# A change to a kernel

A Trainium2 kernel in Tile. Each change is traced through the code before it is run; then its result is given, and at the end why.

## The inputs

From the reference program:

~~~python
kernel_name = 'mk_gnn_preln_d2_gnn_r8_747c07'
~~~

The reference program's inputs, by name, type and shape:

~~~text
x: float32 [12500, 64]
src: int32 [200000]
dst: int32 [200000]
edge_attr_64: float32 [200000, 64]
L0_gnn_W_l: float32 [64, 256]
L0_gnn_b_l: float32 [256]
L0_gnn_W_r: float32 [64, 256]
L0_gnn_b_r: float32 [256]
L0_gnn_W_e: float32 [64, 256]
L0_gnn_att: float32 [4, 64]
L0_gnn_bias: float32 [64]
L0_gnn_gamma: float32 [64]
L0_gnn_beta: float32 [64]
L1_gnn_w_l: float32 [64, 64]
L1_gnn_w_r: float32 [64, 64]
L1_gnn_b: float32 [64]
~~~

## The kernel

This version passes the check below. Parts that the changes do not touch are left out, as marked.

~~~python
from contextlib import ExitStack
import numpy as np
import concourse.bass as bass
import concourse.tile as tile
from concourse import mybir
from concourse._compat import with_exitstack
F32 = mybir.dt.float32
F16 = mybir.dt.float16
F32R = mybir.dt.float32r
BF = mybir.dt.bfloat16
I32 = mybir.dt.int32
AF = mybir.ActivationFunctionType
ALU = mybir.AluOpType
AX = mybir.AxisListType
ENG = mybir.EngineType
PSUM = bass.MemoryType.PSUM
DRAM = bass.MemoryType.DRAM
W = 32
J = 3
EG = 128 * J
SG = 4
B = 8
F = 64
H = 4
D = H * F
C_EA, C_H, XW = 5, 69, 134
CL = 18
CW = 65 + CL
BIG = float(2.0 ** 100)
SLACK = 64
LN_EPS = 1e-5
BN_EPS = 1e-5
SM_EPS = 1e-16
DW = 12
DT_ = 10
DE = 128 * DT_
DENSE = 0.45
LEAD = 6
RING = 24
BUDGET = 1600
def plan(N, E):
    NB = N // 128 + 1
    NG = -(-E // EG)
    lo, hi = [], []
    for g in range(NG):
        nom = (g * EG * N) // E
        lo.append(max(0, min(nom - SLACK, NB * 128 - W)))
        hi.append(max(0, min(nom + SLACK, NB * 128 - W)))
    return NB, NG, lo, hi
def plan1(N, E):
    NB, NG, _, _ = plan(N, E)
    ng = min(NG, -(-int(NG * (1 - DENSE)) // SG) * SG)
    e0 = ng * EG
    nb = max(0, -(-(E - e0) // DE))
    lo, hi = [], []
    for k in range(nb):
        nom = ((e0 + k * DE) * N) // E
        lo.append(max(0, min(nom - SLACK, NB * 128)))
        hi.append(max(0, min(nom + SLACK, NB * 128)))
    return ng, nb, lo, hi
@with_exitstack
def gnn_kernel(ctx, tc, N, E, x_in, src_in, dst_in, dstp_in, dstn_in, base_in, lohi_in, srcd_in, dstd_in, strd_in, strp_in, based_in,
# ... lines 63 to 65 left out
    NB, NG, LO, HI = plan(N, E)
    NG1, ND, DLO, DHI = plan1(N, E)
    NTD = ND * DT_
    NDP = based_in.shape[1]
    NA = max(NB * DW, 128)
    NP = NB * 128
    NT = NG * J
    NGP = base_in.shape[1]
    SP = [ENG.SP]
    const = ctx.enter_context(tc.tile_pool(name="const", bufs=1))
    res = ctx.enter_context(tc.tile_pool(name="res", bufs=1))
    dram = ctx.enter_context(tc.tile_pool(name="dram", bufs=1, space=DRAM))
    first = ExitStack()
    TH = dram.tile([NP, F], F32, name="TH")
    TH1 = dram.tile([NP, F], F32, name="TH1")
    XR = dram.tile([NP, 3, D], BF, name="XR")
    TAB = [dram.tile([NP, H * CW], F32, name=f"TAB{i}") for i in range(2)]
    SAB = [dram.tile([NP, F], F32, name=f"SAB{i}") for i in range(2)]
    SDB = [dram.tile([NP + 128, F], F32, name=f"SDB{i}") for i in range(2)]
    DT = dram.tile([NT, 128], BF, name="DT")
    FT = dram.tile([2, NT, 128], BF, name="FT")
    cst = const.tile([128, 547], F32, name="cst")
# ... lines 88 to 93 left out
    identb = const.tile([128, 128], BF, name="identb")
    nc.vector.tensor_copy(identb[:], ident[:])
    ones = const.tile([128, 128], F32, name="ones")
    nc.vector.memset(ones[:], 1.0)
    onesb = const.tile([96, 128], BF, name="onesb")
    nc.vector.memset(onesb[:], 1.0)
    srcs = res.tile([128, NT], I32, name="srcs")
    nc.sync.dma_start(srcs[:], src_in)
    base_i = res.tile([1, NGP], I32, name="base_i")
    delta = res.tile([128, NG, J], BF, name="delta")
    last = res.tile([128, NG, J], BF, name="last")
    wcat = const.tile([128, D], F32, name="wcat")
    nc.scalar.dma_start(wcat[:], wcat_in)
    wl2 = const.tile([128, 2, F], F32, name="wl2")
    nc.scalar.dma_start(wl2[:], wl2_in)
    wr = const.tile([66, D], F32, name="wr")
    nc.scalar.dma_start(wr[:], wr_in)
    attz = const.tile([128, 2, 47], F32, name="attz")
    nc.scalar.dma_start(attz[:], attz_in)
    w1 = const.tile([128, F], F32, name="w1")
    nc.scalar.dma_start(w1[:], w1_in)
    b1b = const.tile([128, F], F32, name="b1b")
    nc.scalar.dma_start(b1b[:], b1_in.partition_broadcast(128))
    gbb = const.tile([128, 2, F], F32, name="gbb")
    nc.scalar.dma_start(gbb[:], gb_in.partition_broadcast(128))
    tmp = ctx.enter_context(ExitStack())
    tp = tmp.enter_context(tc.tile_pool(name="tmp", bufs=1))
    wec = tp.tile([128, D], F32, name="wec")
    nc.scalar.dma_start(wec[:], wec_in)
    whi = const.tile([128, D], F32R, name="whi")
    nc.vector.tensor_copy(whi[:], wec[:])
    wlo = const.tile([128, D], F32R, name="wlo")
    nc.vector.tensor_tensor(wlo[:], wec[:], whi[:], ALU.subtract)
    boutb = tp.tile([128, 5, F], F32, name="boutb")
    nc.scalar.dma_start(boutb[:], bout_in.partition_broadcast(128))
    browb = tp.tile([128, 2, D], F32, name="browb")
    nc.scalar.dma_start(browb[:], brow_in.partition_broadcast(128))
    bself = tp.tile([128, D], F32, name="bself")
    nc.vector.tensor_tensor(bself[:], browb[:, 0], browb[:, 1], ALU.add)
    def parts(row, n, name):
        p = const.tile([96, n], BF, name=name)
        nc.vector.memset(p[:], 0.0)
        r = tp.tile([1, n], F32, name=name + "_r")
        nc.vector.tensor_copy(r[:], row)
        for q in range(3):
            nc.vector.tensor_copy(p[32 * q:32 * q + 1, :], r[:])
            if q < 2:
                nc.vector.tensor_tensor(r[:], r[:], p[32 * q:32 * q + 1, :], ALU.subtract)
        return p
    bparts = parts(bself[0:1], D, "bparts")
    wself = const.tile([128, D], F32, name="wself")
    nc.vector.tensor_copy(wself[64:128], wcat[64:128])
    nc.vector.tensor_tensor(wself[0:64], wcat[0:64], wr[0:64], ALU.add)
    bout = tp.tile([128, F], F32, name="bout")
# ... lines 148 to 151 left out
    zero = const.tile([128, H * CW], F32, name="zero")
    nc.vector.memset(zero[:], 0.0)
    h0 = res.tile([128, NB, F], F32, name="h0")
    out0 = res.tile([128, NB, F], F32, name="out0")
    rdeg = res.tile([128, NB], F32, name="rdeg")
    h1 = h0
    if ND:
        based_i = res.tile([1, NDP], I32, name="based_i")
        dval = res.tile([128, NTD], F32, name="dval")
        dpos = res.tile([128, NTD], F32, name="dpos")
        dplc = res.tile([DT_ * DW, ND], F32, name="dplc")
    flag = res.tile([1, 2], I32, name="flag")
    def bank(pool, tag, dt=F32):
        n = 512 if dt == F32 else 1024
        return pool.tile([128, n], dt, name=tag, tag=tag)
    halves = {}
    def half():
        if halves.get("of") is not psm:
            halves.update(of=psm, bank=bank(psm, "misc"), n=0)
        halves["n"] += 1
        n = 256 * (halves["n"] % 2)
        return halves["bank"][:, n:n + 256]
    def turn(out_, in_, idn):
        nc.tensor.transpose(out_, in_, idn)
    early = ExitStack()
    psm = early.enter_context(tc.tile_pool(name="psm0", bufs=2, space=PSUM))
    with tc.tile_pool(name="pre", bufs=1) as pre:
        bi = pre.tile([1, NGP], I32, name="bi")
        nc.sync.dma_start(bi[:], base_in)
        lohi = pre.tile([1, 2, NGP], F32, name="lohi")
        nc.sync.dma_start(lohi[:], lohi_in)
        di = pre.tile([128, NT], I32, name="di")
        nc.sync.dma_start(di[:], dst_in)
        bf = pre.tile([1, NGP], F32, name="bf")
# ... lines 186 to 189 left out
        df = pre.tile([128, NG, J], F32, name="df")
# ... lines 191 to 200 left out
        bad = pre.tile([1, 4], F32, name="bad")
        cnt = pre.tile([128, 1], F32, name="cnt")
        ff = pre.tile([128, 2, NT], BF, name="ff")
        dn = pre.tile([128, NT], I32, name="dn")
        nc.sync.dma_start(dn[:], dstp_in)
        dq_ = pre.tile([128, NT], F32, name="dq_")
        nc.vector.tensor_tensor(dq_[:], di[:], dn[:], ALU.subtract)
        nc.vector.tensor_scalar(ff[:, 0], dq_[:], -BIG, None, ALU.mult)
        ok = pre.tile([128, NT], F32, name="ok")
# ... lines 210 to 213 left out
        dn2 = pre.tile([128, NT], I32, name="dn2")
# ... lines 215 to 218 left out
        for c in range(0, NT, 128):
# ... lines 220 to 223 left out
            dts = pre.tile([128, 3, 128], BF, name="dts", bufs=3)
# ... lines 225 to 233 left out
        if NG > 2:
            dd = pre.tile([1, NGP], F32, name="dd")
# ... lines 236 to 239 left out
        if ND:
            def add_bad(v):
                nc.vector.tensor_tensor(bad[:, 0:1], bad[:, 0:1], v, ALU.add)
            def inside(v, n, m, top):
                t = pre.tile([128, m], F32, name="in_t")
                nc.vector.tensor_scalar(t[:n], v, 0.0, None, ALU.is_ge)
                nc.vector.scalar_tensor_tensor(t[:n], v, float(top), t[:n], ALU.is_lt, ALU.mult, accum_out=cnt[:n])
                pc = bank(psm, "misc")
                nc.tensor.matmul(pc[0:1, 0:1], cnt[:n], ones[:n, 0:1], start=True, stop=True)
                nc.vector.tensor_scalar(bad[:, 1:2], pc[0:1, 0:1], float(n * m), None, ALU.is_lt)
                add_bad(bad[:, 1:2])
            bdi = pre.tile([1, NDP], I32, name="bdi")
            nc.sync.dma_start(bdi[:], based_in)
            lhd = pre.tile([1, 2, NDP], F32, name="lhd")
            nc.sync.dma_start(lhd[:], lohid_in)
            bdf = pre.tile([1, NDP], F32, name="bdf")
            nc.vector.tensor_copy(bdf[:], bdi[:])
            nc.vector.tensor_tensor(bdf[:], bdf[:], lhd[:, 0], ALU.max)
            nc.vector.tensor_tensor(bdf[:], bdf[:], lhd[:, 1], ALU.min)
            nc.vector.tensor_copy(based_i[:], bdf[:])
            if ND > 2:
                db2 = pre.tile([1, NDP], F32, name="db2")
                nc.vector.tensor_tensor(db2[:, :ND - 2], bdf[:, 2:ND], bdf[:, :ND - 2], ALU.subtract)
                nc.vector.tensor_scalar(db2[:, :ND - 2], db2[:, :ND - 2], 128.0, None, ALU.is_lt, op1=ALU.add,
                                        accum_out=bad[:, 1:2])
                add_bad(bad[:, 1:2])
            sdi = pre.tile([128, NTD], I32, name="sdi")
            nc.sync.dma_start(sdi[:], srcd_in)
            ddi = pre.tile([128, NTD], I32, name="ddi")
            nc.sync.dma_start(ddi[:], dstd_in)
            tdi = pre.tile([128, NTD], I32, name="tdi")
            nc.sync.dma_start(tdi[:], strd_in.partition_broadcast(128))
            tpi = pre.tile([DT_ * DW, ND], I32, name="tpi")
            nc.sync.dma_start(tpi[:], strp_in)
            q = pre.tile([128, NTD], I32, name="dq")
# ... lines 275 to 278 left out
            d1 = pre.tile([128, NTD], F32, name="d1")
            d2 = pre.tile([128, NTD], F32, name="d2")
            nc.vector.tensor_copy(d1[:], ddi[:])
            nc.vector.tensor_copy(d2[:], tdi[:])
            nc.vector.tensor_tensor(d1[:], d1[:], d2[:], ALU.subtract)
            inside(d1[:], 128, NTD, DW)
            nc.vector.scalar_tensor_tensor(dval[:], dval[:], float(DW), d1[:], ALU.mult, ALU.add)
            pb = bank(psm, "misc")
            nc.tensor.matmul(pb[:DT_ * DW, :ND], ones[0:1, :DT_ * DW], bdf[:, :ND], start=True, stop=True)
            nc.vector.tensor_copy(dplc[:], tpi[:])
            nc.vector.tensor_tensor(dplc[:], dplc[:], pb[:DT_ * DW, :ND], ALU.subtract)
            nc.vector.tensor_scalar(dplc[:], dplc[:], cst[:DT_ * DW, 418:419], None, ALU.add)
            inside(dplc[:], DT_ * DW, ND, 128)
# ... lines 292 to 295 left out
    def norm(wk, xv, hv, nb):
        s = wk.tile([128, nb], F32, name="ln_s")
        nc.vector.tensor_reduce(s[:], xv, AX.X, ALU.add)
        nc.vector.tensor_scalar(s[:], s[:], 1.0 / F, None, ALU.mult)
        xc = wk.tile([128, nb, F], F32, name="ln_xc")
        nc.vector.tensor_tensor(xc[:], xv, s[:].unsqueeze(2).to_broadcast([128, nb, F]), ALU.subtract)
        sq = wk.tile([128, nb, F], F32, name="ln_sq")
        nc.scalar.activation(sq[:], xc[:], AF.Square)
        v = wk.tile([128, nb], F32, name="ln_v")
# ... lines 305 to 310 left out
    CH = 14
    with tc.tile_pool(name="ln", bufs=2) as wk:
        for c in range(0, NB, CH):
            nb = min(CH, NB - c)
            xc = wk.tile([128, CH, F], F32, name="xc", bufs=4)
            nc.sync.dma_start(xc[:, :nb, :], x_in.rearrange("(b p) f -> p b f", p=128)[:, c:c + nb, :])
            hv = h0[:, c:c + nb, :]
            norm(wk, xc[:, :nb, :], hv, nb)
            nc.sync.dma_start(TH.rearrange("(b p) w -> p b w", p=128)[:, c:c + nb, :], hv)
    def bc(ap, n):
        a = [list(q) for q in ap.ap]
        return bass.AP(ap.tensor, ap.offset, [a[0], [0, n]] + a[1:])
    neu = zero[:]
    z64 = zero[:, :64]
    def init0(c, n):
        for i in range(2):
            nc.sync.dma_start(TAB[i].rearrange("(b p) w -> p b w", p=128)[:, c:c + n, :], bc(neu, n))
    def init1(c, n):
        for i in range(2):
            nc.scalar.dma_start(SAB[i].rearrange("(b p) w -> p b w", p=128)[:, c:c + n, :], bc(z64, n))
    early.close()
    ps = first.enter_context(tc.tile_pool(name="ps", bufs=1, space=PSUM))
    psy = first.enter_context(tc.tile_pool(name="psy", bufs=2, space=PSUM))
    psm = first.enter_context(tc.tile_pool(name="psm", bufs=1, space=PSUM))
    hts = [const.tile([66, 128], F32, name=f"hts{i}") for i in range(2)]
    for t in hts:
        nc.vector.memset(t[:], 1.0)
    def xr_block(wk, b):
        yield 0, 0
        pt = half()
        turn(pt[:64, :128], h0[:, b, :], ident[:])
        ht = hts[b % 2]
        nc.scalar.copy(ht[0:64, :], pt[:64, :128])
        yield 335, 2
        px = half()
        nc.tensor.matmul(px[:, :D], ht[:], wr[:], start=True, stop=True)
        xr = wk.tile([128, 3, D], BF, name="xr")
        rr = wk.tile([128, D], F32, name="rr")
        nc.scalar.copy(xr[:, 0, :], px[:, :D])
        nc.vector.tensor_tensor(rr[:], px[:, :D], xr[:, 0, :], ALU.subtract)
        yield 335, 2
        nc.scalar.copy(xr[:, 1, :], rr[:])
        nc.vector.tensor_tensor(xr[:, 2, :], rr[:], xr[:, 1, :], ALU.subtract)
        nc.sync.dma_start(XR[b * 128:(b + 1) * 128], xr[:])
    class Group:
        pass
    def att_load(wk, g, dtb, base):
        s = Group()
        s.g, s.gx, s.base, s.dtb = g, gx[:, g % RING], base, dtb
        s.xrw = wk.tile([96, D], BF, name="xrw", bufs=6)
        nc.sync.dma_start(s.xrw[:], XR[bass.ds(base, W)].rearrange("n q c -> q n c"))
        return s
    def att_hot(wk, pair):
        q, n = pair[0].g % SG, len(pair)
        oh = wk.tile([96, 2 * EG], BF, name="oh", bufs=3)
        nc.vector.tensor_scalar(oh[:, :n * EG], pair[0].dtb[:, q * EG:(q + n) * EG], nrow[:96], None, ALU.is_equal)
        for k, s in enumerate(pair):
            s.oh = oh[:, k * EG:(k + 1) * EG]
    def att_turn_x(wk, s):
        px = bank(ps, "xt")
        for j in range(J):
            turn(px[:, 128 * j:128 * (j + 1)], s.gx[:, j, C_EA:C_EA + 128], ident[:])
        s.xh = wk.tile([128, EG], F32R, name="xh", bufs=3)
        nc.scalar.copy(s.xh[:], px[:, :EG])
        s.xl = wk.tile([128, EG], F32R, name="xl", bufs=3)
        nc.vector.tensor_tensor(s.xl[:], px[:, :EG], s.xh[:], ALU.subtract)
    def att_lin(wk, s):
        py = psy.tile([128, 2, 512], F32, name="y", tag="y")
        for hf in range(2):
            nc.tensor.matmul(py[:, hf, :EG], s.xrw[:, 128 * hf:128 * (hf + 1)], s.oh, start=True, stop=False)
            for k, (w, x) in enumerate(((whi, s.xh), (wlo, s.xh), (whi, s.xl))):
                nc.tensor.matmul(py[:, hf, :EG], w[:, 128 * hf:128 * (hf + 1)], x[:], start=False, stop=(k == 2))
        t = wk.tile([128, 2, EG], F32, name="t", bufs=2)
        nc.scalar.mul(t[:], py[:, :, :EG], 0.2)
        s.lr = wk.tile([128, 2, EG], F32, name="lr", bufs=3)
        nc.vector.tensor_tensor(s.lr[:], py[:, :, :EG], t[:], ALU.max)
    def att_score(pair, S, k, end):
        for hf in range(2):
            for u in range(2):
                c = 32 * (2 * u + hf)
                nc.tensor.matmul(S[c:c + 32, :EG], attz[:, hf, 15 - k:47 - k], pair[min(u, len(pair) - 1)].lr[:, hf, :],
                                 start=(k == 0), stop=end)
    def soft_copy(wk, t):
        t.s = wk.tile([128, EG], F32, name="s", bufs=1)
        nc.scalar.copy(t.s[:], t.S[:, :EG])
    def soft_scan(wk, t):
        t.f = wk.tile([128, EG], F32, name="f", bufs=1)
        nc.vector.tensor_tensor_scan(t.f[:], t.fl[:, 0], t.s[:], -BIG, ALU.add, ALU.max)
        t.m = wk.tile([128, EG], F32, name="m", bufs=1)
        nc.vector.tensor_tensor_scan(t.m[:, ::-1], t.fl[:, 1, ::-1], t.f[:, ::-1], -BIG, ALU.add, ALU.max)
        nc.vector.tensor_tensor(t.s[:], t.s[:], t.m[:], ALU.subtract)
    def soft_turn_m(wk, t):
        pm = bank(ps, "o")
        for j in range(J):
            turn(pm[:, 128 * j:128 * (j + 1)], t.m[:, 128 * j:128 * (j + 1)], ident[:])
        nk = (t.n + 1) // 2
        t.mt = wk.tile([128, J, 2, B // 2, H], F32, name="mt")
        nc.scalar.copy(t.mt.rearrange("p j u k h -> p (j u) h k")[:, :, :, :nk],
                       pm[:, :EG].rearrange("p (c h k) -> p c h k", h=H, k=16)[:, :, :, :nk])
    def soft_max_out(t):
        for u in range(min(2, t.n)):
            nk = (t.n - u + 1) // 2
            g = t.g0 + u
            for j in range(J):
                nc.vector.tensor_tensor(
                    gx[:, g % RING:g % RING + 2 * nk - 1:2, j, 0:H], t.mt[:, j, u, :nk],
                    last[:, g:g + 2 * nk - 1:2, j].unsqueeze(2).to_broadcast([128, nk, H]), ALU.mult)
    def soft_exp(wk, t):
        nc.scalar.activation(t.f[:], t.s[:], AF.Exp)
    def soft_turn_e(wk, t):
        pe = bank(ps, "o")
        for j in range(J):
            turn(pe[:, 128 * j:128 * (j + 1)], t.f[:, 128 * j:128 * (j + 1)], ident[:])
        nk = (t.n + 1) // 2
        t.et = wk.tile([128, B // 2, J * 2 * H], F32, name="et")
        nc.scalar.copy(t.et[:, :nk].rearrange("p k c -> p c k"),
                       pe[:, :EG].rearrange("p (c k) -> p c k", k=16)[:, :, :nk])
    def att_weigh(wk, t, k):
        g, n = t.g0 + 2 * k, min(2, t.n - 2 * k)
        a = Group()
        a.g, a.n = g, n
        a.s0 = wk.tile([128, J, 2, W], F32, name="s0")
# ... lines 433 to 437 left out
        a.wg = wk.tile([128, J * 2, H, W], F32, name="wg", bufs=2)
# ... lines 439 to 442 left out
    def att_sum(wk, a, sts):
        po = bank(ps, "o")
        for u in range(a.n):
            x = gx[:, (a.g + u) % RING]
            for j in range(J):
                for h in range(H):
                    nc.tensor.matmul(po[32 * h:32 * h + W, CW * u + 65:CW * (u + 1)], a.s0[:, j, u],
                                     x[:, j, CL * h:CL * (h + 1)], start=(j == 0), stop=(j == J - 1))
            for j in range(J):
                nc.tensor.matmul(po[:, CW * u:CW * u + 65], a.wg[:, 2 * j + u].rearrange("p h n -> p (h n)"),
                                 x[:, j, C_H:XW], start=(j == 0), stop=(j == J - 1))
        o = wk.tile([128, 2, CW], F32, name="o", bufs=4)
        nc.scalar.copy(o[:, :a.n].rearrange("p u c -> p (u c)"), po[:, :CW * a.n])
        for u in range(a.n):
            g = a.g + u
            nc.sync.dma_start(TAB[g % 2][bass.ds(sts[g].base, W)].rearrange("n (h c) -> h n c", h=H), o[:, u])
    def att_node(wk, hb, tabs, ob, rdb):
        yield 0, 4
        G = wk.tile([128, 2, H, CW], F32, name="G", bufs=4)
        for i in range(2):
            nc.sync.dma_start(G[:, i].rearrange("p h c -> p (h c)"), tabs[i])
        yield 450, 4
        ls = wk.tile([128, H * CL], F32, name="ls")
        hx = wk.tile([128, 128], F32, name="hx", bufs=3)
        nc.vector.tensor_tensor(ls.rearrange("p (h c) -> p h c", h=H), G[:, 0, :, 65:CW], G[:, 1, :, 65:CW], ALU.add)
        nc.vector.tensor_scalar(rdb, ls[:, 4:5], 1.0, None, ALU.max)
        nc.vector.reciprocal(rdb, rdb)
        nc.vector.tensor_scalar(hx[:, 64:128], ls[:, C_EA:C_H], rdb, None, ALU.mult)
        nc.scalar.copy(hx[:, 0:64], hb)
        yield 0, 2
        pt = half()
        turn(pt[:, :128], hx[:], ident[:])
        hxt = wk.tile([128, 128], F32, name="hxt")
        nc.scalar.copy(hxt[:], pt[:, :128])
        yield 335, 2
        py = half()
        for hf in range(2):
            c = slice(128 * hf, 128 * (hf + 1))
            nc.tensor.matmul(py[:, c], bparts[:, c], onesb[:], start=True, stop=False)
            nc.tensor.matmul(py[:, c], wself[:, c], hxt[:], start=False, stop=True)
        t = wk.tile([128, D], F32, name="yt")
        nc.scalar.mul(t[:], py[:, :D], 0.2)
        nc.vector.tensor_tensor(t[:], py[:, :D], t[:], ALU.max)
        yield 300, 2
        pn = half()
        for hf in range(2):
            nc.tensor.matmul(pn[:, 2 * hf:2 * hf + 2], t[:, 128 * hf:128 * (hf + 1)], attz[:, hf, 15:47:16],
                             start=True, stop=True)
        w = wk.tile([128, 3, H], F32, name="w", bufs=3)
        nc.vector.tensor_scalar(w[:, 0:2], G[:, :, :, 64], 0.5, -BIG, ALU.is_lt, ALU.mult)
        nc.vector.tensor_tensor(w[:, 0:2], w[:, 0:2], G[:, :, 0, 65:69], ALU.add)
        nc.vector.tensor_copy(w[:, 2], pn[:, 0:H])
        nm = wk.tile([128, H], F32, name="nm")
        nc.vector.tensor_reduce(nm[:], w.rearrange("p i h -> p h i"), AX.X, ALU.max)
        nc.vector.tensor_tensor(w[:], w[:], nm[:].unsqueeze(1).to_broadcast([128, 3, H]), ALU.subtract)
        yield 420, 2
        nc.scalar.activation(w[:], w[:], AF.Exp)
        wd = wk.tile([128, 2, H], F32, name="wd")
        nc.vector.tensor_tensor(wd[:], w[:, 0:2], G[:, :, :, 64], ALU.mult)
        dn = wk.tile([128, H], F32, name="dn")
# ... lines 503 to 507 left out
        yield 335, 2
        a = wk.tile([128, D], F32, name="a", bufs=2)
        for h in range(H):
            nc.scalar.mul(a[:, F * h:F * (h + 1)], hx[:, 0:64], w[:, 2, h:h + 1])
        for i in range(2):
            gw = wk.tile([128, H, F], F32, name="gw")
# ... lines 514 to 516 left out
            if i == 0:
                yield 335, 1
        yield 0, 2
# ... lines 520 to 522 left out
        at = wk.tile([128, 2, 128], F32, name="at")
        nc.scalar.copy(at.rearrange("p i n -> p (i n)"), pa[:, :256])
        yield 0, 2
        po = half()
        nc.tensor.matmul(po[:, :F], onesb[:], boutp[:], start=True, stop=False)
        for i in range(2):
            nc.tensor.matmul(po[:, :F], at[:, i, :], wl2[:, i, :], start=False, stop=(i == 1))
        nc.scalar.copy(ob, po[:, :F])
    with tc.tile_pool(name="wk", bufs=2) as wk:
        xr_at, fin_at, ini_at = {}, {}, {}
        CI = 7
        NR = (NG + 1) // 2
        for b in range(NB):
            g = next((g for g in range(NG) if HI[g] + W > 128 * b), NG - 1)
            xr_at.setdefault(max(-1, g // 2 - 7), []).append(b)
            g = next((g for g in range(NG) if LO[g] >= 128 * (b + 1)), NG)
            fin_at.setdefault(min(NG - 1, g) // 2, []).append(b)
        for c in range(0, NB, CI):
            g = next((g for g in range(NG) if HI[g] + W > 128 * c), NG - 1)
            ini_at.setdefault(max(-1, g // 2 - 4), []).append((c, min(CI, NB - c)))
        dtbs, st, steps = {}, {}, []
        gx = wk.tile([128, RING, J, XW], F32, name="gx", bufs=1)
        nc.vector.memset(gx[:, :, :, 4:5], 1.0)
        nc.vector.memset(gx[:, :, :, XW - 1:XW], 1.0)
        fls = [wk.tile([128, 2, EG], BF, name=f"fl{k}", bufs=1) for k in range(2)]
        for t in fls:
            nc.vector.memset(t[:], 0.0)
        def pair(r):
            return [g for g in (2 * r, 2 * r + 1) if g < NG]
        def fetch(r):
            if r < NR:
                g, n = 2 * r, len(pair(r))
                nc.sync.dma_start(gx[:, g % RING:g % RING + n, :, C_EA:C_H],
                                  ea_in[g * EG:(g + n) * EG].rearrange("(u j p) f -> p u j f", j=J, p=128))
            for g in pair(r):
                if g % SG == 0:
                    n = min(SG, NG - g)
                    dtb = dtbs[g // SG] = wk.tile([96, SG * EG], BF, name="dtb", bufs=3)
                    nc.sync.dma_start(dtb[:, :n * EG],
                                      DT[g * J:(g + n) * J].rearrange("t p -> (t p)").partition_broadcast(96))
                x = gx[:, g % RING]
                for j in range(J):
                    t = g * J + j
                    nc.gpsimd.indirect_dma_start(out=x[:, j, C_H:XW - 1], out_offset=None, in_=TH[:],
                                                 in_offset=bass.IndirectOffsetOnAxis(ap=srcs[:, t:t + 1], axis=0))
        def load(r):
            for g in pair(r):
                for b in range((HI[g] + W - 1) // 128 + 1):
                    finish(("xr", b))
                base = nc.values_load(base_i[0:1, g:g + 1], engines=SP, min_val=LO[g], max_val=HI[g],
                                      skip_runtime_bounds_check_because="clamped to these bounds on the chip")
                st[g] = att_load(wk, g, dtbs[g // SG], base)
        def open_batch(g0):
            t = Group()
            t.g0, t.n = g0, min(B, NG - g0)
            t.fl = fls[g0 // B % 2]
            for u in range(min(2, t.n)):
                nk = (t.n - u + 1) // 2
                for h in range(H):
                    c = 64 * u + 16 * h
                    nc.sync.dma_start(t.fl[c:c + nk], FT[:, g0 * J:(g0 + t.n) * J].rearrange("q (g j) p -> g q (j p)", j=J)[u:t.n:2])
            t.S = bank(ps, "S")
            return t
        credit = [0]
        turn_no = [0]
        def step(budget=BUDGET // 2):
            credit[0] = min(credit[0] + budget, 2 * budget)
            turn_no[0] += 1
            for k in list(steps):
                (c, at), gen, _ = k
                if c <= max(credit[0], 0) and at <= turn_no[0]:
                    credit[0] -= c
                    v = next(gen, None)
                    if v is None:
                        steps.remove(k)
                    else:
                        k[0] = v[0], turn_no[0] + v[1]
        def finish(what):
            for k in [k for k in steps if k[2] == what]:
                for _ in k[1]:
                    pass
                steps.remove(k)
        for r in range(LEAD // 2):
            fetch(r)
        for c, n in ini_at[-1]:
            init0(c, n)
        for b in xr_at[-1]:
            for _ in xr_block(wk, b):
                pass
        for r in range(min(2, NR)):
# ... lines 613 to 617 left out
        with tc.manual_schedule(engines={ENG.PE, ENG.Activation, ENG.DVE}):
            i = 0
            while i <= NR or soft or todo or wait or done:
                for c, n in ini_at.get(i, []):
                    init0(c, n)
                for b in xr_at.get(i, []):
                    steps.append([(0, 0), xr_block(wk, b), ("xr", b)])
# ... lines 625 to 632 left out
                if 1 <= i <= NR:
# ... lines 634 to 637 left out
                    if p[-1] == bat.g0 + bat.n - 1:
                        soft.append([0, bat])
                for k in soft:
                    if k[0] == 1:
# ... lines 642 to 644 left out
                if todo:
                    wait.append(att_weigh(wk, *todo.pop(0)))
                step()
                if len(now) > 1:
# ... lines 649 to 662 left out
                if done:
# ... lines 664 to 667 left out
                    for b in fin_at.get(a.g // 2, []):
                        sl = slice(128 * b, 128 * (b + 1))
                        steps.append([(0, 0), att_node(wk, h0[:, b, :], [TAB[k][sl] for k in range(2)], out0[:, b, :], rdeg[:, b:b + 1]),
                                      ("node", b)])
# ... lines 672 to 675 left out
                i += 1
        while steps:
            step(10 ** 9)
    first.close()
    psm = ctx.enter_context(tc.tile_pool(name="psm2", bufs=2, space=PSUM))
    def same(wk, dst):
        df = wk.tile([128, 1], F32, name="v_df")
        nc.vector.tensor_copy(df[:], dst)
        dw = wk.tile([128, 128], F32, name="v_dw")
# ... lines 685 to 687 left out
        eq = wk.tile([128, 128], F32, name="v_eq")
        nc.vector.tensor_scalar(eq[:], pt[:, :128], df[:], None, ALU.is_equal)
        tr = wk.tile([128, 128], F32, name="v_tr")
        nc.vector.tensor_tensor(tr[:], eq[:], lowtri, ALU.mult)
        rk = wk.tile([128, 1], F32, name="v_rk")
# ... lines 693 to 695 left out
        ri = wk.tile([128, 1], I32, name="v_ri")
        nc.vector.tensor_copy(ri[:], rk[:])
        return eq, ri
    def gather(out, table, idx):
        nc.gpsimd.indirect_dma_start(out=out, out_offset=None, in_=table[:],
                                     in_offset=bass.IndirectOffsetOnAxis(ap=idx, axis=0))
    def scatter(table, idx, src):
        nc.gpsimd.indirect_dma_start(out=table[:], out_offset=bass.IndirectOffsetOnAxis(ap=idx, axis=0),
                                     in_=src, in_offset=None, bounds_check=NP - 1, oob_is_err=False)
    def indices(wk, g):
        ix = wk.tile([128, 2, J], I32, name="v_ix")
        nc.sync.dma_start(ix[:, 0, :], src_in.rearrange("p (g j) -> p g j", j=J)[:, bass.ds(g, 1), :])
        nc.sync.dma_start(ix[:, 1, :], dst_in.rearrange("p (g j) -> p g j", j=J)[:, bass.ds(g, 1), :])
        return ix
    def rows(t, b):
        return t.rearrange("(b p) w -> b p w", p=128)[bass.ds(b, 1)].rearrange("b p w -> (b p) w")
    def slow_att_tile(wk, g, j, ix, ea, attb):
        src, dst = ix[:, 0, j:j + 1], ix[:, 1, j:j + 1]
        eq, ri = same(wk, dst)
        hs = wk.tile([128, 2 * F], F32, name="v_hs")
        gather(hs[:, 0:F], TH, src)
        nc.vector.tensor_copy(hs[:, F:2 * F], ea[:, j, :])
        hd = wk.tile([128, F], F32, name="v_hd")
        gather(hd[:], TH, dst)
        st = wk.tile([128, H, CW], F32, name="v_st")
        gather(st.rearrange("p h c -> p (h c)"), TAB[0], dst)
        pt = bank(psm, "misc")
        turn(pt[:, 0:128], hs[:], ident[:])
        turn(pt[:64, 128:256], hd[:], ident[:])
        xt = wk.tile([128, 128], F32, name="v_xt")
        nc.vector.tensor_copy(xt[:], pt[:, 0:128])
        ht = wk.tile([66, 128], F32, name="v_ht")
        nc.vector.memset(ht[:], 1.0)
        nc.vector.tensor_copy(ht[0:64, :], pt[:64, 128:256])
        py = bank(psm, "misc")
        nc.tensor.matmul(py[:, :D], xt[:], wcat[:], start=True, stop=False)
        nc.tensor.matmul(py[:, :D], ht[:], wr[:], start=False, stop=True)
        t = wk.tile([128, D], F32, name="v_t")
        nc.scalar.mul(t[:], py[:, :D], 0.2)
        nc.vector.tensor_tensor(t[:], py[:, :D], t[:], ALU.max)
        nc.vector.tensor_tensor(t[:], t[:], attb[:], ALU.mult)
        al = wk.tile([128, H], F32, name="v_al")
        nc.vector.tensor_reduce(al[:], t.rearrange("p (h f) -> p h f", h=H), AX.X, ALU.add)
        mk = wk.tile([128, 128], F32, name="v_mk")
        nc.vector.tensor_scalar(mk[:], eq[:], BIG, -BIG, ALU.mult, ALU.add)
        nm = wk.tile([128, H], F32, name="v_nm")
        for h in range(H):
            aw = wk.tile([128, 128], F32, name="v_aw")
# ... lines 744 to 746 left out
            nc.vector.tensor_tensor(aw[:], pa[:, :128], mk[:], ALU.add)
            nc.vector.tensor_reduce(nm[:, h:h + 1], aw[:], AX.X, ALU.max)
        om = wk.tile([128, H], F32, name="v_om")
        nc.vector.tensor_scalar(om[:], st[:, :, 64], 0.5, -BIG, ALU.is_lt, ALU.mult)
        nc.vector.tensor_tensor(om[:], om[:], st[:, 0, 65:69], ALU.add)
        nc.vector.tensor_tensor(nm[:], nm[:], om[:], ALU.max)
        wo = wk.tile([128, 2, H], F32, name="v_wo")
        nc.vector.tensor_tensor(wo[:, 0, :], om[:], nm[:], ALU.subtract)
        nc.vector.tensor_tensor(wo[:, 1, :], al[:], nm[:], ALU.subtract)
        nc.scalar.activation(wo[:], wo[:], AF.Exp)
        r = wk.tile([128, H, 65], F32, name="v_r")
# ... lines 758 to 767 left out
        e1 = wk.tile([128, H * CL], F32, name="v_e1")
# ... lines 769 to 780 left out
    with tc.tile_pool(name="slow", bufs=1) as wk:
        attb = wk.tile([128, D], F32, name="attb")
# ... lines 783 to 786 left out
        with tc.For_i(0, n_g, 1) as g:
            ix = indices(wk, g)
            ea = wk.tile([128, J, F], F32, name="v_ea")
# ... lines 790 to 793 left out
        with tc.For_i(0, n_b, 1) as b:
            hb = wk.tile([128, F], F32, name="v_hb")
            nc.vector.tensor_copy(hb[:].unsqueeze(1), h0[:, bass.ds(b, 1), :])
            ob = wk.tile([128, F], F32, name="v_ob")
            rb = wk.tile([128, 1], F32, name="v_rb")
# ... lines 799 to 802 left out
    late = ctx.enter_context(tc.tile_pool(name="late", bufs=1))
    xs = late.tile([128, NB, F], F32, name="xs")
# ... lines 805 to 809 left out
    iota16 = late.tile([128, NA], F16, name="iota16")
    with tc.tile_pool(name="io", bufs=1) as io:
        iof = io.tile([128, NA], F32, name="iof")
        nc.sync.dma_start(iof[:], iota_in.partition_broadcast(128))
        nc.vector.tensor_copy(iota16[:], iof[:])
    with tc.tile_pool(name="mid", bufs=1) as wk:
        nc.vector.tensor_scalar(out0[:, NB - 1, :], out0[:, NB - 1, :], nmask, None, ALU.mult)
        s = wk.tile([128, F], F32, name="bn_s")
# ... lines 818 to 820 left out
        mu = wk.tile([128, F], F32, name="mu")
# ... lines 822 to 824 left out
        v = wk.tile([128, F], F32, name="bn_v")
        sq = wk.tile([128, NB, F], F32, name="bn_sq")
# ... lines 827 to 830 left out
        sd = wk.tile([128, F], F32, name="sd")
# ... lines 832 to 835 left out
        with tc.tile_pool(name="midc", bufs=2) as wc:
# ... lines 837 to 850 left out
    psa = ctx.enter_context(tc.tile_pool(name="psa", bufs=5, space=PSUM))
    psd = ctx.enter_context(tc.tile_pool(name="psd", bufs=1, space=PSUM))
    def sage_group(wk, g, gy, base):
        q = g % SG
        s0 = wk.tile([128, J, W], F16, name="s1")
# ... lines 856 to 862 left out
        o = wk.tile([32, F], F32, name="o1", bufs=4)
        nc.scalar.copy(o[:], po[0:32, 0:64])
        nc.sync.dma_start(SAB[g % 2][bass.ds(base, W)], o[:])
    AC = -(-NB // 3)
    assert AC * DW <= 512
    def dense_tile(wk, t, at, k):
        ohp = wk.tile([128, 128], F16, name="ohp", bufs=3)
        nc.vector.tensor_scalar(ohp[:], iota16[:, 0:128], dpos[:, t:t + 1], None, ALU.is_equal)
        oha = wk.tile([128, NA], F16, name="oha", bufs=3)
# ... lines 872 to 881 left out
    def dense_sum(wk, k, at, base):
        M = DT_ * DW
# ... lines 884 to 889 left out
        ds = wk.tile([M, 128], F32, name="ds")
        nc.scalar.copy(ds[:], pd[:M, :128])
        pl = wk.tile([M, 128], F32, name="pl")
# ... lines 893 to 896 left out
        o = wk.tile([128, F], F32, name="od")
        nc.scalar.copy(o[:], po[:, :F])
        nc.sync.dma_start(SDB[k % 2][bass.ds(base, 128)], o[:])
    def sage_node(wk, hb, xb, rdb, sabs, ob):
        n = len(sabs)
        S = wk.tile([128, 4, F], F32, name="S")
# ... lines 903 to 906 left out
        hx = wk.tile([128, 128], F32, name="hx1")
# ... lines 908 to 911 left out
        hxt = wk.tile([128, 128], F32, name="hxt1")
# ... lines 913 to 915 left out
        o = wk.tile([128, F], F32, name="of")
# ... lines 917 to 919 left out
    def touched(b):
        g = [g for g in range(NG1) if LO[g] < 128 * (b + 1) and HI[g] + W > 128 * b]
        k = [k for k in range(ND) if DLO[k] < 128 * (b + 1) and DHI[k] + 128 > 128 * b]
        return (SAB if g else []) + (SDB if k else []), max(g, default=-1), max(k, default=-1)
    with tc.tile_pool(name="wk1", bufs=2) as wk:
        per = NTD / max(1, NG1)
        gys, at = {}, None
        t = k = 0
        sums = []
        def fetch1(c):
            g = c * SG
            n = min(SG, NG1 - g)
            gy = gys[c] = wk.tile([128, SG, J, 2, F], F16, name="gy", bufs=4)
            g32 = gy.bitcast(F32)
            for q in range(n):
                for j in range(J):
                    i = (g + q) * J + j
                    nc.gpsimd.indirect_dma_start(
                        out=g32[:, q, j].rearrange("p t w -> p (t w)"), out_offset=None, in_=TH1[:],
                        in_offset=bass.IndirectOffsetOnAxis(ap=srcs[:, i:i + 1], axis=0))
        def step():
            if sums and next(sums[0], 1):
                sums.pop(0)
# ... lines 943 to 947 left out
        def init(tabs, which, top):
            end = NB + which
            for b in range(min(end, top)):
                if b not in inited[which]:
                    n = min(7, end - b)
                    for i in range(2):
                        nc.scalar.dma_start(tabs[i].rearrange("(b p) w -> p b w", p=128)[:, b:b + n, :], bc(z64, n))
                    inited[which].update(range(b, b + n))
        if ND:
            inited[1].update(range(DLO[0] // 128))
        for g in range(NG1 + 1):
# ... lines 959 to 965 left out
            while t < (NTD if g >= NG1 - 1 else min(NTD, int(per * (g + 1)))):
                if t % DT_ == 0:
                    at = wk.tile([128, NB, DT_ * DW], F16, name="at")
# ... lines 969 to 989 left out
    with tc.tile_pool(name="slow1", bufs=1) as wk:
        with tc.For_i(0, n_b, 1) as b:
            nc.sync.dma_start(rows(SAB[0], b), z64)
        with tc.For_i(0, n_g, 1) as g:
            ix = indices(wk, g)
            for j in range(J):
                eq, ri = same(wk, ix[:, 1, j:j + 1])
                eh = wk.tile([128, 128], F16, name="v_eh")
                nc.vector.tensor_copy(eh[:], eq[:])
                hs = wk.tile([128, 2, F], F16, name="v_h1")
                gather(hs.bitcast(F32).rearrange("p t w -> p (t w)"), TH1, ix[:, 0, j:j + 1])
                st = wk.tile([128, F], F32, name="v_s1")
# ... lines 1002 to 1007 left out
        with tc.For_i(0, n_b, 1) as b:
            hb = wk.tile([128, F], F32, name="v_hb1")
            nc.vector.tensor_copy(hb[:].unsqueeze(1), h1[:, bass.ds(b, 1), :])
            xb = wk.tile([128, F], F32, name="v_xb1")
            nc.vector.tensor_copy(xb[:].unsqueeze(1), xs[:, bass.ds(b, 1), :])
            rb = wk.tile([128, 1], F32, name="v_rb1")
            nc.vector.tensor_copy(rb[:], rdeg[:, bass.ds(b, 1)])
            sage_node(wk, hb[:], xb[:], rb[:], [rows(SAB[0], b)], rows(out, b))
_INS = ["x", "src", "dst", "edge_attr_64", "L0_gnn_W_l", "L0_gnn_b_l", "L0_gnn_W_r", "L0_gnn_b_r", "L0_gnn_W_e",
        "L0_gnn_att", "L0_gnn_bias", "L0_gnn_gamma", "L0_gnn_beta", "L1_gnn_w_l", "L1_gnn_w_r", "L1_gnn_b"]
def layout(inputs):
    a = {k: np.ascontiguousarray(inputs[k]) for k in _INS}
    N, E = a["x"].shape[0], a["src"].shape[0]
    NB, NG, LO, HI = plan(N, E)
    NP, EP, NGP = NB * 128, NG * EG, -(-NG // SG) * SG
# ... lines 1023 to 1055 left out
    NDP = max(1, ND)
# ... lines 1057 to 1091 left out
def kernel(**inputs):
# ... lines 1093 to 1099 left out
    for name, a in lay.items():
        arrays[f"in_{name}_dram"] = a
        args.append(nc.dram_tensor(f"in_{name}_dram", a.shape, _mybir.dt.from_np(a.dtype), kind="ExternalInput").ap())
    args.append(nc.dram_tensor("out_0_dram", (NP, F), F32, kind="ExternalOutput").ap())
# ... lines 1104 to 1108 left out
~~~

## The check

Each version is built for the chip and then run in the instruction-level simulator with its race detector on. The run must end, and the outputs must be finite and agree with the reference within bounds. A version can fail by a data race, a semaphore race, a deadlock, NaN or inf, wrong values, a read of memory that it has not written, or a refusal by the build. The simulator fills memory that was never written with NaN and refuses most reads of bytes that still belong to an earlier tile. Tile gives a tile its slot at its first write; tiles of one tag take their slots in the order in which the code first writes them, while other ready work may be reordered; a deadlock over slots is found when the kernel is built. The race detector takes semaphore waits and drains, with what follows from them, as order. Queue order serves between TensorE's matmuls and transposes, except in the row-tile case below; on another engine it does not order a compute instruction's write after an earlier compute instruction's read, whatever the distance. It also counts as data races, when nothing orders them, two engines on one PSUM bank and 32-partition quadrant, reads included; two matmuls from different row tiles of one tiling mode into one bank and quadrant; and two Pool instructions in which different Q7 cores both read or both write the same 16 partitions, the cores being counted from each operand's start partition. A wait on an engine's compute instruction covers its earlier compute instructions. Most reads of SBUF or PSUM bytes last written under another tensor's name are refused, padding included.

## Change 1, to the kernel above

~~~diff
--- before.py
+++ after.py
@@ -336,19 +336,20 @@
     for t in hts:
         nc.vector.memset(t[:], 1.0)
     def xr_block(wk, b):
-        yield 0, 0
+        yield 0, 0, 1
         pt = half()
         turn(pt[:64, :128], h0[:, b, :], ident[:])
         ht = hts[b % 2]
         nc.scalar.copy(ht[0:64, :], pt[:64, :128])
-        yield 335, 2
+        yield 335, 2, 1
         px = half()
         nc.tensor.matmul(px[:, :D], ht[:], wr[:], start=True, stop=True)
         xr = wk.tile([128, 3, D], BF, name="xr")
         rr = wk.tile([128, D], F32, name="rr")
+        nc.scalar.copy(rr[:], px[:, :D])
         nc.scalar.copy(xr[:, 0, :], px[:, :D])
-        nc.vector.tensor_tensor(rr[:], px[:, :D], xr[:, 0, :], ALU.subtract)
-        yield 335, 2
+        nc.vector.tensor_tensor(rr[:], rr[:], xr[:, 0, :], ALU.subtract)
+        yield 335, 2, 0
         nc.scalar.copy(xr[:, 1, :], rr[:])
         nc.vector.tensor_tensor(xr[:, 2, :], rr[:], xr[:, 1, :], ALU.subtract)
         nc.sync.dma_start(XR[b * 128:(b + 1) * 128], xr[:])
@@ -362,7 +363,7 @@
         return s
     def att_hot(wk, pair):
         q, n = pair[0].g % SG, len(pair)
-        oh = wk.tile([96, 2 * EG], BF, name="oh", bufs=3)
+        oh = wk.tile([96, 2 * EG], BF, name="oh")
         nc.vector.tensor_scalar(oh[:, :n * EG], pair[0].dtb[:, q * EG:(q + n) * EG], nrow[:96], None, ALU.is_equal)
         for k, s in enumerate(pair):
             s.oh = oh[:, k * EG:(k + 1) * EG]
@@ -451,17 +452,17 @@
             for j in range(J):
                 nc.tensor.matmul(po[:, CW * u:CW * u + 65], a.wg[:, 2 * j + u].rearrange("p h n -> p (h n)"),
                                  x[:, j, C_H:XW], start=(j == 0), stop=(j == J - 1))
-        o = wk.tile([128, 2, CW], F32, name="o", bufs=4)
+        o = wk.tile([128, 2, CW], F32, name="o", bufs=3)
         nc.scalar.copy(o[:, :a.n].rearrange("p u c -> p (u c)"), po[:, :CW * a.n])
         for u in range(a.n):
             g = a.g + u
             nc.sync.dma_start(TAB[g % 2][bass.ds(sts[g].base, W)].rearrange("n (h c) -> h n c", h=H), o[:, u])
     def att_node(wk, hb, tabs, ob, rdb):
-        yield 0, 4
-        G = wk.tile([128, 2, H, CW], F32, name="G", bufs=4)
+        yield 0, 4, 0
+        G = wk.tile([128, 2, H, CW], F32, name="G", bufs=5)
         for i in range(2):
             nc.sync.dma_start(G[:, i].rearrange("p h c -> p (h c)"), tabs[i])
-        yield 450, 4
+        yield 450, 4, 0
         ls = wk.tile([128, H * CL], F32, name="ls")
         hx = wk.tile([128, 128], F32, name="hx", bufs=3)
         nc.vector.tensor_tensor(ls.rearrange("p (h c) -> p h c", h=H), G[:, 0, :, 65:CW], G[:, 1, :, 65:CW], ALU.add)
@@ -469,33 +470,35 @@
         nc.vector.reciprocal(rdb, rdb)
         nc.vector.tensor_scalar(hx[:, 64:128], ls[:, C_EA:C_H], rdb, None, ALU.mult)
         nc.scalar.copy(hx[:, 0:64], hb)
-        yield 0, 2
+        yield 0, 2, 1
         pt = half()
         turn(pt[:, :128], hx[:], ident[:])
         hxt = wk.tile([128, 128], F32, name="hxt")
         nc.scalar.copy(hxt[:], pt[:, :128])
-        yield 335, 2
+        yield 335, 2, 1
         py = half()
         for hf in range(2):
             c = slice(128 * hf, 128 * (hf + 1))
             nc.tensor.matmul(py[:, c], bparts[:, c], onesb[:], start=True, stop=False)
             nc.tensor.matmul(py[:, c], wself[:, c], hxt[:], start=False, stop=True)
         t = wk.tile([128, D], F32, name="yt")
+        y = wk.tile([128, D], F32, name="ys", bufs=1)
         nc.scalar.mul(t[:], py[:, :D], 0.2)
-        nc.vector.tensor_tensor(t[:], py[:, :D], t[:], ALU.max)
-        yield 300, 2
+        nc.scalar.copy(y[:], py[:, :D])
+        nc.vector.tensor_tensor(t[:], y[:], t[:], ALU.max)
+        yield 300, 2, 1
         pn = half()
         for hf in range(2):
             nc.tensor.matmul(pn[:, 2 * hf:2 * hf + 2], t[:, 128 * hf:128 * (hf + 1)], attz[:, hf, 15:47:16],
                              start=True, stop=True)
         w = wk.tile([128, 3, H], F32, name="w", bufs=3)
+        nc.scalar.copy(w[:, 2], pn[:, 0:H])
         nc.vector.tensor_scalar(w[:, 0:2], G[:, :, :, 64], 0.5, -BIG, ALU.is_lt, ALU.mult)
         nc.vector.tensor_tensor(w[:, 0:2], w[:, 0:2], G[:, :, 0, 65:69], ALU.add)
-        nc.vector.tensor_copy(w[:, 2], pn[:, 0:H])
         nm = wk.tile([128, H], F32, name="nm")
         nc.vector.tensor_reduce(nm[:], w.rearrange("p i h -> p h i"), AX.X, ALU.max)
         nc.vector.tensor_tensor(w[:], w[:], nm[:].unsqueeze(1).to_broadcast([128, 3, H]), ALU.subtract)
-        yield 420, 2
+        yield 420, 2, 0
         nc.scalar.activation(w[:], w[:], AF.Exp)
         wd = wk.tile([128, 2, H], F32, name="wd")
         nc.vector.tensor_tensor(wd[:], w[:, 0:2], G[:, :, :, 64], ALU.mult)
@@ -505,7 +508,7 @@
         nc.vector.reciprocal(dn[:], dn[:])
         nc.vector.scalar_tensor_tensor(w[:], w[:], 1.0 / H, dn[:].unsqueeze(1).to_broadcast([128, 3, H]), ALU.mult,
                                        ALU.mult)
-        yield 335, 2
+        yield 335, 2, 0
         a = wk.tile([128, D], F32, name="a", bufs=2)
         for h in range(H):
             nc.scalar.mul(a[:, F * h:F * (h + 1)], hx[:, 0:64], w[:, 2, h:h + 1])
@@ -515,14 +518,14 @@
                 nc.scalar.mul(gw[:, h], G[:, i, h, 0:64], w[:, i, h:h + 1])
             nc.vector.tensor_tensor(a[:], a[:], gw.rearrange("p h f -> p (h f)"), ALU.add)
             if i == 0:
-                yield 335, 1
-        yield 0, 2
+                yield 335, 1, 0
+        yield 0, 2, 1
         pa = half()
         for i in range(2):
             turn(pa[:, 128 * i:128 * (i + 1)], a[:, 128 * i:128 * (i + 1)], ident[:])
-        at = wk.tile([128, 2, 128], F32, name="at")
+        at = wk.tile([128, 2, 128], F32, name="at", bufs=1)
         nc.scalar.copy(at.rearrange("p i n -> p (i n)"), pa[:, :256])
-        yield 0, 2
+        yield 0, 2, 1
         po = half()
         nc.tensor.matmul(po[:, :F], onesb[:], boutp[:], start=True, stop=False)
         for i in range(2):
@@ -584,19 +587,21 @@
             t.S = bank(ps, "S")
             return t
         credit = [0]
-        turn_no = [0]
+        turn_no, begin = [0], [0]
         def step(budget=BUDGET // 2):
             credit[0] = min(credit[0] + budget, 2 * budget)
             turn_no[0] += 1
+            pe = 0
             for k in list(steps):
-                (c, at), gen, _ = k
-                if c <= max(credit[0], 0) and at <= turn_no[0]:
+                (c, at, p), gen, _ = k
+                if c <= max(credit[0], 0) and at <= turn_no[0] and (pe + p <= 2 or budget > 10 ** 6):
                     credit[0] -= c
+                    pe += p
                     v = next(gen, None)
                     if v is None:
                         steps.remove(k)
                     else:
-                        k[0] = v[0], turn_no[0] + v[1]
+                        k[0] = v[0], turn_no[0] + v[1], v[2]
         def finish(what):
             for k in [k for k in steps if k[2] == what]:
                 for _ in k[1]:
@@ -621,7 +626,7 @@
                 for c, n in ini_at.get(i, []):
                     init0(c, n)
                 for b in xr_at.get(i, []):
-                    steps.append([(0, 0), xr_block(wk, b), ("xr", b)])
+                    steps.append([(0, 0, 0), xr_block(wk, b), ("xr", b)])
                 fetch(i + LEAD // 2)
                 if i + 2 < NR:
                     load(i + 2)
@@ -667,7 +672,8 @@
                         del st[g]
                     for b in fin_at.get(a.g // 2, []):
                         sl = slice(128 * b, 128 * (b + 1))
-                        steps.append([(0, 0), att_node(wk, h0[:, b, :], [TAB[k][sl] for k in range(2)], out0[:, b, :], rdeg[:, b:b + 1]),
+                        begin[0] = max(begin[0] + 5, turn_no[0])
+                        steps.append([(0, begin[0], 0), att_node(wk, h0[:, b, :], [TAB[k][sl] for k in range(2)], out0[:, b, :], rdeg[:, b:b + 1]),
                                       ("node", b)])
                 done, wait = done + wait, []
                 if i + 2 < NR:
~~~

### Trace

1. Hunks in order.
 - `xr_block`: yields gain a third field; `rr` is filled by a ScalarE copy of `px`, then VectorE subtracts in place. Tags `xr`, `rr`; half of the `misc` bank.
 - `att_hot`: `oh` goes from 3 slots to the pool's 2.
 - `att_sum`: `o` goes from 4 to 3.
 - `att_node`: `G` 4 to 5; third yield field; new tag `ys` (1 slot); `at` 2 to 1; `w[:, 2]` written by ScalarE.
 - `step`: reads three fields, caps steps with p=1 at two per turn unless the budget is huge.
 - Two `steps.append` sites: three fields; nodes start at `begin[0] = max(begin[0] + 5, turn_no[0])`.

2. Arity. `(c, at, p), gen, _ = k` needs triples, and `v[2]` needs three yielded values. `xr_block` has three yields, all changed. The yields of `att_node` are 0,4 / 450,4 / 0,2 / 335,2 / 300,2 / 420,2 / 335,2 / 335,1 / 0,2 / 0,2, and all ten carry the field. Both append sites pass triples. `finish` and the direct loop over `xr_at[-1]` discard the value. This closes.

3. `rr` path. `nc.scalar.copy(rr[:], px[:, :D])` writes all 256 fp32 columns, then `xr[:, 0, :]` gets the bf16 rounding, then `rr = rr - xr0`. An fp32 copy keeps the value, so the parts equal the earlier ones. The in-place operands have the same address and step, all in SBUF from partition 0. Both PSUM readers of `px` are now on ScalarE; the Trainium skill lists ScalarE as able to read PSUM in any dtype. Tile generates the waits to VectorE. Numbers stand.

4. `ys` and `w`. `y` is written whole by `nc.scalar.copy(y[:], py[:, :D])` before `max(y, t)`, with `t` = 0.2·py, the same leaky ReLU. `w[:, 2]` is written by ScalarE from `pn[:, 0:H]`, `w[:, 0:2]` by VectorE, and the reduction over all three follows. No byte of `w` is read unwritten.

5. The shared bank. `half()` alternates columns 0–255 and 256–511 of one tile. Each accumulating group (`py`, `po`) opens and closes within one stage, so no other `start=True` falls inside it on TensorE. For `py`, the second `hf` start clears bits of the whole bank, but the first half is already complete and its data stays. Engine pairs on the bank are ordered by Tile's same-bank tracking inside one tile. Nothing new races.

6. Can `oh` with 2 slots deadlock, VectorE being in manual order? The two starting passes `for r in range(min(2, NR))` and the closing `if i + 2 < NR:` fit hot vectors made two pairs ahead, but the calling lines are left out. If so, trip 0 ends by writing pair 2 into pair 0's slot, after the `att_lin` of pair 0; a middle trip does the same for i+2 and i; on the last trips none is written. Two live pairs need two slots. The printed lines show no third one; the placement itself is not printed.

7. `o` with 3 slots. ScalarE's copy waits for an SP DMA three pairs back. That DMA may wait for earlier writes of `TAB`. The other question is whether `G` can be over-subscribed in code order.

8. Node timetable from its start T: `G` loaded at +4; `ls`, `hx` at +8; `pt` +10; `py` +12; `pn`, `w` +14; exp +16; `a` and the first half of the weighted sum +18; second half +19; `pa`, `at` +21; `po` +23. Starts are at least 5 apart. Reuse by slots:
 - `G`, 5 slots: node 5 loads at 29, node 0 last reads at 19.
 - `hx`, 3 slots: node 3 writes at 23, node 0 last reads at 18.
 - `w`, 3 slots: 29 against 19.
 - `a`, 2 slots: 28 against 21.
 - `yt`, 2 slots: 22 against 14.
 - `at`, 1 slot: node 1 writes at 26, node 0 reads at 23.
 - `ys`, 1 slot: used and freed within one stage.
 Every reuse comes later in code order than the last use. Step 7's chain then ends at an already issued instruction.

9. Can the cap or credit compress that, so that node k+1 writes `at` before node k's `po`? `steps` is walked in append order, so node k takes a PE place before k+1. The PE turns +10, +12, +14, +21, +23 are 0, 2, 4, 1, 3 modulo 5: spaced nodes use one place a turn, leaving one. To catch up three turns, k would need two older PE steps on each of those turns. Older `xr` entries have two PE stages each and are also forced out by `finish(("xr", b))` in `load`; newer ones stand behind k in the list. Nodes cost 2175 per 5 turns, 435 a turn against 800 credited. A sustained lag is not supported by these numbers.

10. `xr` and `rr`, 2 slots, alive from stage 2 to stage 3 two turns later. At one `xr` place per turn, A at t, B at t+1, C at t+2: A's stage 3 at t+2 precedes C in list order. Three `xr` blocks appended together with both places free would give A, B at t and C at t+1, one too many. Before the change, however, credit up to 1600 let three 335 steps run in one turn, over-subscribing the same two slots; that burst is therefore excluded by the passing build's `xr_at` spread, which the change leaves alone.

11. Drain. `while steps: step(10 ** 9)` lifts the cap and credit but keeps `at <= turn_no[0]`; `turn_no` rises each call, so the queued starts come due 5 apart and the loop ends. It still precedes `first.close()`, so the `psm` bank is live.

12. Late node loads. Is `TAB` overwritten before a delayed `G` read? `fin_at` takes the first g with `LO[g] >= 128 * (b + 1)`, so later windows start beyond block b. Outside the nodes, `out0` and `rdeg` are consumed only after the drain, and `h0` is overwritten only after it. Delay is harmless.

13. Space per partition: `G` +2656, `ys` +1024, `oh` −1536, `o` −664 (672 padded), `at` −1024: about +450 bytes. The total cannot be formed because lines are missing; growth is small.

14. Weighing. No certain fault was found. The riskiest new access is the single `at` slot, closed by `begin[0] = max(begin[0] + 5, turn_no[0])` with list-order priority. Residual risks are a slot deadlock under an uneven graph and the extra 450 bytes. The forecast is that the version passes.

Verdict before the run: it passes the check (chance of passing: 77 in 100).

### Result

The version passed the check.

## Why change 1 passed

A near version deadlocked:

~~~text
DeadlockException: Deadlock detected!
Tile at_40679 (needed by I-40680, InstTensorCopy from kernel.py::527) is waiting for a slot of tag 'at' (without tag= or offset=, a tile's tag is its name) of pool 'wk' (bufs=1); all of that tag's slots are held by at_40675.
If the tiles on a line above must be live at the same time, raise bufs= for their tag or give some of them another tag.
  line 1110, in kernel: with _tile.TileContext(nc) as tc:
~~~

From that version to this one:

~~~diff
--- before.py
+++ after.py
@@ -364,5 +364,5 @@
     def att_hot(wk, pair):
         q, n = pair[0].g % SG, len(pair)
-        oh = wk.tile([96, 2 * EG], BF, name="oh", bufs=3)
+        oh = wk.tile([96, 2 * EG], BF, name="oh")
         nc.vector.tensor_scalar(oh[:, :n * EG], pair[0].dtb[:, q * EG:(q + n) * EG], nrow[:96], None, ALU.is_equal)
         for k, s in enumerate(pair):
@@ -453,5 +453,5 @@
                 nc.tensor.matmul(po[:, CW * u:CW * u + 65], a.wg[:, 2 * j + u].rearrange("p h n -> p (h n)"),
                                  x[:, j, C_H:XW], start=(j == 0), stop=(j == J - 1))
-        o = wk.tile([128, 2, CW], F32, name="o", bufs=4)
+        o = wk.tile([128, 2, CW], F32, name="o", bufs=3)
         nc.scalar.copy(o[:, :a.n].rearrange("p u c -> p (u c)"), po[:, :CW * a.n])
         for u in range(a.n):
@@ -460,5 +460,5 @@
     def att_node(wk, hb, tabs, ob, rdb):
         yield 0, 4, 0
-        G = wk.tile([128, 2, H, CW], F32, name="G", bufs=4)
+        G = wk.tile([128, 2, H, CW], F32, name="G", bufs=5)
         for i in range(2):
             nc.sync.dma_start(G[:, i].rearrange("p h c -> p (h c)"), tabs[i])
@@ -588,6 +588,5 @@
             return t
         credit = [0]
-        turn_no = [0]
-        turn_no = [0]
+        turn_no, begin = [0], [0]
         def step(budget=BUDGET // 2):
             credit[0] = min(credit[0] + budget, 2 * budget)
@@ -674,5 +673,6 @@
                     for b in fin_at.get(a.g // 2, []):
                         sl = slice(128 * b, 128 * (b + 1))
-                        steps.append([(0, 0, 0), att_node(wk, h0[:, b, :], [TAB[k][sl] for k in range(2)], out0[:, b, :], rdeg[:, b:b + 1]),
+                        begin[0] = max(begin[0] + 5, turn_no[0])
+                        steps.append([(0, begin[0], 0), att_node(wk, h0[:, b, :], [TAB[k][sl] for k in range(2)], out0[:, b, :], rdeg[:, b:b + 1]),
                                       ("node", b)])
                 done, wait = done + wait, []
~~~

The tightest place is the single slot of `at`. A node fills it by `nc.scalar.copy(at.rearrange("p i n -> p (i n)"), pa[:, :256])` and last reads it in the `po` matmuls, one yield of two turns later. `begin[0] = max(begin[0] + 5, turn_no[0])` gives nodes due turns at least five apart. A node due at the current `turn_no` is first served by the next `step`, one turn late, so starts are at least four turns apart: from its start a node writes `at` at +21 and reads it at +23, while the next node writes at +25 at the earliest, if none lags. List order serves the older node first.

The near version already had the three-field yields, but appended nodes with `(0, 0, 0)`. Nodes appended together then advance in step, and the limit `pe + p <= 2` lets two reach the `pa` stage in one turn; the final drain has no limit at all. The second `at` is written in code order before the first one's reader is issued, and that reader writes the shared `misc` bank, which the second copy reads first in code order, so Tile's same-bank tracking makes the reader wait for the copy and its slot is never freed.

The message names `at_40679` waiting on `at_40675` with `bufs=1`. The two ids are four apart, so likely two nodes in one turn; it does not name the nodes. The deciding rule is from the check's text and the message: tiles of one tag get slots in code order, and one slot admits one live tile; it deadlocks when the holder's reader itself waits for the copy that needs the slot, as here over the shared bank. The earlier kernel left `at` at the pool's two slots. The near build gave no program, so nothing of it reached a chip.

The trace in hindsight. The forecast was right. Step 8 decided it, with step 9: recounted, `at` is written at +21, read at +23, and next written at +26, or at +25 when the first node is served one turn late; the PE turns 10, 12, 14, 21, 23 are 0, 2, 4, 1, 3 modulo 5; the costs sum to 2175. Step 8's "Starts are at least 5 apart" is false by one turn: a node appended with `begin[0]` equal to `turn_no[0]` first runs in the next `step`, so the following node can start four turns after it. Its reuse checks still hold with that turn taken off. Step 9's "one place a turn" fails in the same case, since +14 of the first node is then +10 of the next and both places are taken. Step 6 rested on left-out calls of `att_hot`. Step 10's exclusion of a three-block `xr` burst was an inference, and step 9's "not supported" stopped short of a proof. The pass settles, for this input, the doubts over slots of `oh`, `o`, `xr` and `rr`, and over space, where the growth recounts to 448 bytes.

To carry over. When interleaved generators share a one-slot tag held across a yield, compute each stage's turn and check that start spacing, not a per-turn cap alone, keeps the next writer after the last reader.
